# A change to a kernel

A Trainium2 kernel in raw Bass. Each change is traced through the code before it is run; then its result is given, and at the end why.

## The inputs

From the reference program:

~~~python
kernel_name = 'mk_cond_resid_d1_seqx_r4_8c6c49'
_drawn_inputs = setup_inputs
def setup_inputs(seed: int=0):
    np.random.seed(seed)
    _w = jnp.asarray
    def _rec_inputs():
        import jax
        import jax.numpy as jnp
        _rk = jax.random.key(seed)
        x = -0.0002928 + 1 * jax.random.normal(jax.random.fold_in(_rk, 1), (64, 64, 256), jnp.float32)
        _lenS = 64 - jax.random.randint(jax.random.fold_in(_rk, 7), (64,), 0, max(1, 64 // 4) + 1, jnp.int32)
        _lenS2 = 64 - jax.random.randint(jax.random.fold_in(_rk, 8), (64,), 0, max(1, 64 // 4) + 1, jnp.int32)
        cond_256 = -0.106481 + 1.03144 * jax.random.normal(jax.random.fold_in(_rk, 11), (64, 64), jnp.float32)
        return (x, cond_256)
    x, cond_256 = _rec_inputs()
    def _L0_cond_setup():
        import jax, jax.numpy as jnp
        import numpy as np
        TOP_K = 2
        EPS = 1e-06
        B, S, H, G, E, M = (2, 512, 256, 64, 8, 512)
        key = jax.random.key(seed)
        ks = jax.random.split(key, 16)
        s_h = 1.0 / np.sqrt(H)
        s_g = 1.0 / np.sqrt(G)
        s_m = 1.0 / np.sqrt(M)
        return {'x': jax.random.normal(ks[0], (B, S, H), jnp.float32), 'genre_embed': jax.random.normal(ks[1], (B, 1, G), jnp.float32), 'rms_w': jnp.ones((H,), jnp.float32), 'wg_W': jax.random.normal(ks[2], (H, E), jnp.float32) * s_h, 'wg_b': jnp.zeros((E,), jnp.float32), 'gg_W': jax.random.normal(ks[3], (G, E), jnp.float32) * s_g, 'gg_b': jnp.zeros((E,), jnp.float32), 'W1': jax.random.normal(ks[4], (E, H, M), jnp.float32) * s_h, 'b1': jnp.zeros((E, M), jnp.float32), 'W2': jax.random.normal(ks[5], (E, M, M), jnp.float32) * s_m, 'b2': jnp.zeros((E, M), jnp.float32), 'W3': jax.random.normal(ks[6], (E, M, H), jnp.float32) * s_m, 'b3': jnp.zeros((E, H), jnp.float32)}
    _L0_cond_all = _L0_cond_setup()
    _L0_cond_in = {k: v for k, v in _L0_cond_all.items() if k in ('rms_w', 'wg_W', 'wg_b', 'gg_W', 'gg_b', 'W1', 'b1', 'W2', 'b2', 'W3', 'b3')}
    del _L0_cond_all
    return {'x': x, 'cond_256': cond_256, 'L0_cond_rms_w': _L0_cond_in['rms_w'], 'L0_cond_wg_W': _L0_cond_in['wg_W'], 'L0_cond_wg_b': _L0_cond_in['wg_b'], 'L0_cond_gg_W': _L0_cond_in['gg_W'], 'L0_cond_gg_b': _L0_cond_in['gg_b'], 'L0_cond_W1': _L0_cond_in['W1'], 'L0_cond_b1': _L0_cond_in['b1'], 'L0_cond_W2': _L0_cond_in['W2'], 'L0_cond_b2': _L0_cond_in['b2'], 'L0_cond_W3': _L0_cond_in['W3'], 'L0_cond_b3': _L0_cond_in['b3']}
def setup_inputs(seed=0):
    import zlib
    import numpy as np
    out = dict(_drawn_inputs(seed))
    spreads = {'L0_cond_rms_w': (1.0, 0.2),
     'L0_cond_wg_b': (0.0, 0.1),
     'L0_cond_gg_b': (0.0, 0.1),
     'L0_cond_b1': (0.0, 0.32),
     'L0_cond_b2': (0.0, 0.1),
     'L0_cond_b3': (0.0, 0.1)}
    factors = {}
    for name, (base, spread) in spreads.items():
        noise = np.random.default_rng([zlib.crc32(name.encode()), seed]).standard_normal(out[name].shape)
        drawn = base * np.exp(spread * noise) if base else spread * noise
        out[name] = jnp.asarray(drawn.astype(out[name].dtype))
    for name, factor in factors.items():
        out[name] = (out[name] * factor).astype(out[name].dtype)
    return out
~~~

## The kernel

This version passes the check below. Parts that the changes do not touch are left out, as marked.

~~~python
from contextlib import ExitStack
import concourse.bass as bass
from concourse import mybir
ALU = mybir.AluOpType
ACT = mybir.ActivationFunctionType
AX = mybir.AxisListType
RED = bass.bass_isa.ReduceOp
F32 = mybir.dt.float32
F16 = mybir.dt.float16
I32 = mybir.dt.int32
U32 = mybir.dt.uint32
P = 128
E = 8
H = 256
M = 512
N = 4096
J = N // P
G = 64
KH = H // P
KM = M // P
T = 256
SUB = T // P
TILES = (2 * N - E) // T + E
COLS = TILES * SUB
MAXT = N // T
RING = 3
GROUPS = TILES // RING
assert TILES % RING == 0
CHUNK = 2048
CHUNKS = 2 * E
WE = 2 * CHUNK
W1_AT, W3_AT, W2_AT = 0, KH * M, KH * M + KM * H
STAGES = 3
PRM = 12 + H
TOP_LOG = 15
WSCALE = float(2.0 ** 14)
EPS = 1e-6
# ... lines 38 to 50 stand in the diff
    with ExitStack() as ctx:
        def sb(name, shape, dt):
            return ctx.enter_context(nc.sbuf_tensor(name, shape, dt))
        def sem(name):
            return ctx.enter_context(nc.semaphore(name))
        w_hi = sb("w_hi", [P, E * WE], F16)
        w_lo = sb("w_lo", [P, E * WE], F16)
        stage = sb("stage", [P, STAGES, CHUNK], F32)
        prm = sb("prm", [P, E, PRM], F32)
        area = sb("area", [P, J * H], F32)
        ident = sb("ident", [P, P], F32)
        tab_from = sb("tab_from", [P, COLS], I32)
        tab_to = sb("tab_to", [P, COLS], I32)
        tab_w = sb("tab_w", [P, COLS], F32)
        etile = sb("etile", [P, TILES], I32)
        cfrom = sb("cfrom", [P, RING, SUB], I32)
# ... lines 67 to 73 stand in the diff
        packed = sb("packed", [P, KH + KH * E + 2 * E * KM], F32)
        rmsw = packed[:, 0:KH]
        wg_in = packed[:, KH:KH + KH * E].rearrange("p (k e) -> p k e", k=KH)
        bias_in = packed[:, KH + KH * E:].rearrange("p (e c) -> p e c", e=E)
        wgs = sb("wgs", [P, KH, E], F32)
        cond_g = sb("cond_g", [G + 2, P + E], F32)
        cond_s, ggw_s = cond_g[:, 0:P], cond_g[:, P:P + E]
        sel_f = sb("sel_f", [P, 64], F32)
        ssq = sb("ssq", [P, J], F32)
        var = sb("var", [P, J], F32)[:, :]
        rstd = sb("rstd", [P, J], F32)[:, :]
        wsq = sb("wsq", [P, CHUNKS, 2], F32)
        fsq = sb("fsq", [P, CHUNKS, 2], F32)
        fpow = sb("fpow", [P, CHUNKS, 2], F32)
        expo = sb("expo", [P, E, 5], I32)
        scale = sb("scale", [P, E, 5], F32)
        inv_scale = sb("inv_scale", [P, E, 5], F32)
# ... lines 91 to 96 stand in the diff
        k_tile = sb("k_tile", [P, MAXT], F32)
        i_tile = sb("i_tile", [P, TILES], F32)
        part, whole = small[:, 0, :], small[:, 1, :]
        xmax, xmax_all = small[:, 2, 0:1], small[:, 3, 0:1]
# ... lines 101 to 107 stand in the diff
            return area[:, at[0] - cols:at[0]]
        h1_32, h2_32 = take(KM * T), take(KM * T)
        h1_hi, h1_lo, h2_hi, h2_lo = (take(KM * T // 2).bitcast(F16) for _ in range(4))
        xg = take(RING * SUB * H).rearrange("p (s u h) -> p s u h", s=RING, u=SUB)
        xt_hi, xt_lo = (take(KH * T // 2).bitcast(F16) for _ in range(2))
        y32 = take(SUB * H)
        yb = take(RING * SUB * H).rearrange("p (s u h) -> p s u h", s=RING, u=SUB)
# ... lines 115 to 121 stand in the diff
        cmp_n = take(E * MAXT)
# ... lines 123 to 130 stand in the diff
        wt = take(2 * J)
        wt_h = take(2 * J)
# ... lines 133 to 139 stand in the diff
        assert at[0] <= J * H
        def chunk_scale(q, a):
            which = 2 if q % 2 else a
            return scale[:, q // 2, which:which + 1]
# ... lines 144 to 149 stand in the diff
            return ap.rearrange("p (e j) -> p j e", e=E)
        def over_j(ap):
            return ap.unsqueeze(2).to_broadcast([P, E, J])
        def over_e(ap):
# ... lines 154 to 160 stand in the diff
        s_const = sem("s_const")
        s_cid = sem("s_cid")
        s_small = sem("s_small")
        s_x = [sem(f"s_x{c}") for c in range(4)]
        s_w = [sem(f"s_w{c}") for c in range(STAGES)]
        s_out0 = sem("s_out0")
        s_b3 = sem("s_b3")
# ... lines 168 to 174 stand in the diff
        s_wsq = sem("s_wsq")
        s_pool = sem("s_pool")
        s_wsc = sem("s_wsc")
        s_whi = sem("s_whi")
        s_low_p = sem("s_low_p")
        s_low_v = sem("s_low_v")
        s_dve = sem("s_dve")
        s_diff = sem("s_diff")
        s_exp = sem("s_exp")
        s_sel = sem("s_sel")
        s_cnt = sem("s_cnt")
        s_hot = sem("s_hot")
# ... lines 187 to 192 stand in the diff
        s_prm = sem("s_prm")
        s_cw = sem("s_cw")
        s_xg = [sem(f"s_xg{s}") for s in range(RING)]
# ... lines 196 to 204 left out
        s_h2h = sem("s_h2h")
        s_h2 = sem("s_h2")
        s_l3 = sem("s_l3")
# ... lines 208 to 223 stand in the diff
            sp.dma_start(packed[:, :], small_in).then_inc(s_small, 16)
            for c in range(4):
                js = J // 4
                sp.dma_start(area[:, c * js * H:(c + 1) * js * H],
                             x.rearrange("(p j) h -> p (j h)", p=P)[:, c * js * H:(c + 1) * js * H])\
                  .then_inc(s_x[c], 16)
            for q in range(CHUNKS):
# ... lines 231 to 233 left out
                if q == STAGES - 1:
                    sp.dma_start(prm[:, :, 12:PRM], b3.unsqueeze(0).to_broadcast([P, E, H])).then_inc(s_b3, 16)
                if q == EARLY + STAGES - 1:
                    sp.dma_start(out, x).then_inc(s_out0, 16)
        @block.gpsimd
        def _(pool):
            chain = [0]
            def link(ins):
                chain[0] += 1
                ins.then_inc(s_pool, 1)
                pool.wait_ge(s_pool, chain[0])
            link(pool.memset(ident[:, :], 0.0))
            pool.affine_select(out=ident[:, :], in_=ident[:, :], compare_op=ALU.not_equal, fill=1.0,
# ... lines 247 to 254 stand in the diff
            pool.iota(iota_c[:, :], pattern=[[1, COLS]], base=0, channel_multiplier=0,
                      allow_small_or_imprecise_dtypes=True).then_inc(s_const, 1)
            pool.iota(rank[:, :], pattern=[[-1, E]], base=E, channel_multiplier=0,
                      allow_small_or_imprecise_dtypes=True).then_inc(s_const, 1)
            def power_of_two(to, exponent, value):
                link(pool.tensor_scalar(exponent, value.bitcast(I32), 2.0 ** -MANT, BIAS + 50.0, ALU.mult, ALU.min))
                return pool.tensor_scalar(to.bitcast(I32), exponent, float(TOP_LOG), 2.0 ** MANT, ALU.add, ALU.mult)
            def inverse(to, exponent):
                return pool.tensor_scalar(to.bitcast(I32), exponent, -2.0 ** MANT,
                                          (2.0 * BIAS - TOP_LOG) * 2.0 ** MANT, ALU.mult, ALU.add)
            def weight_scales(q):
                e, to, w = q // 2, 2 * (q % 2), 2 - q % 2
                pool.wait_ge(s_wsq, 2 * q + 2)
                link(pool.partition_all_reduce(fsq[:, q, :], wsq[:, q, :], P, RED.add))
                if q % 2:
                    link(pool.tensor_tensor(fsq[:, q, 0:1], fsq[:, q, 0:1], fsq[:, q, 1:2], ALU.add))
                link(pool.tensor_tensor(fpow[:, q, 0:w], fsq[:, q, 0:w], halves[:, 0:w], ALU.pow))
                power_of_two(scale[:, e, to:to + w], expo[:, e, to:to + w], fpow[:, q, 0:w]).then_inc(s_wsc, 1)
            pool.iota(tokv[:, :], pattern=[[1, J]], base=-N // 2, channel_multiplier=J,
                      allow_small_or_imprecise_dtypes=True).then_inc(s_const, 1)
            pool.iota(k_tile[:, :], pattern=[[T, MAXT]], base=0, channel_multiplier=0,
                      allow_small_or_imprecise_dtypes=True).then_inc(s_const, 1)
            pool.iota(i_tile[:, :], pattern=[[1, TILES]], base=0, channel_multiplier=0,
                      allow_small_or_imprecise_dtypes=True).then_inc(s_const, 1)
            def parameters(first, n):
                es = slice(first, first + n)
                one, two = bound[:, es, 0], bound[:, es, 1]
                w1_sq, w2_sq = fsq[:, 2 * first:2 * (first + n):2, 0], fsq[:, 2 * first + 1:2 * (first + n):2, 0]
                link(pool.tensor_scalar(one, w1_sq, xmax4, None, ALU.mult))
                link(pool.tensor_tensor(one, one, whole[:, es], ALU.add))
                link(pool.tensor_tensor(two, one, w2_sq, ALU.mult))
                link(pool.tensor_tensor(two, two, whole[:, E + first:E + first + n], ALU.add))
                link(pool.tensor_tensor(bpow[:, es, :].rearrange("p e c -> p (e c)"),
                                        bound[:, es, :].rearrange("p e c -> p (e c)"), halves[:, 0:2 * n], ALU.pow))
                link(power_of_two(scale[:, es, 3:5], expo[:, es, 3:5], bpow[:, es, :]))
                link(inverse(inv_scale[:, es, :], expo[:, es, :]))
                c1, c2, c3 = (prm[:, es, c] for c in range(3))
                s1, s3, s2, sh1, sh2 = (scale[:, es, c] for c in range(5))
                inv_s1, inv_s3, inv_s2, inv_sh1, inv_sh2 = (inv_scale[:, es, c] for c in range(5))
                pool.tensor_scalar(c1, sh1, inv_sx, None, ALU.mult)
                pool.tensor_tensor(c2, sh2, inv_sh1, ALU.mult)
                pool.tensor_tensor(c3, inv_sh2, inv_s3, ALU.mult)
                for at, sh in ((4, sh1), (8, sh2)):
                    bias = prm[:, es, at:at + 4]
                    link(pool.tensor_tensor(bias, bias, sh.unsqueeze(2).to_broadcast([P, n, 4]), ALU.mult))
                pool.tensor_tensor(c1, c1, inv_s1, ALU.mult)
                return pool.tensor_tensor(c2, c2, inv_s2, ALU.mult)
            def low_parts(q):
                for a in range(2):
                    if by_gpsimd(q, a):
                        at_w = q * CHUNK + a * HALF
                        pool.wait_ge(s_whi, 2 * q + a + 1)
                        pool.tensor_tensor(w_lo[:, at_w:at_w + HALF], stage[:, q % STAGES, a * HALF:(a + 1) * HALF],
                                           w_hi[:, at_w:at_w + HALF], ALU.subtract).then_inc(s_low_p, 1)
            for c in range(4):
                pool.wait_ge(s_var, c + 1)
                js = slice(c * J // 4, (c + 1) * J // 4)
                pool.tensor_tensor(rstd[:, js], var[:, js], halves[:, js], ALU.pow).then_inc(s_pow, 1)
            for q in range(EARLY):
                weight_scales(q)
                if q == 0:
                    pool.wait_ge(s_norm, 1)
                    link(pool.partition_all_reduce(xmax_all, xmax, P, RED.max))
                    link(pool.partition_all_reduce(whole, part, P, RED.add))
                    link(pool.tensor_tensor(xpow, xmax_all, halves[:, 0:1], ALU.pow))
                    link(pool.tensor_scalar(xmax4, xmax_all, 4.0, None, ALU.mult))
# ... lines 321 to 332 stand in the diff
                pool.wait_ge(s_idx, copied)
                pool.sem_inc(s_own, 1)
                for u in range(SUB):
# ... lines 336 to 339 left out
            def copy_parameters(i, s):
                e = pool.value_load(etile[0:1, bass.ds(i, 1)], min_val=0, max_val=E - 1)
                pool.tensor_copy(cprm[:, s, :], prm[:, :, :].rearrange("p e c -> p (e c)")
                                 [:, bass.ds(e * PRM, PRM)]).then_inc(s_prm, 1)
            def add_rows(i, s):
                for u in range(SUB):
                    pool.indirect_dma_start(
                        out=out, out_offset=bass.IndirectOffsetOnAxis(ap=cto[:, s, u:u + 1].bitcast(U32), axis=0),
                        in_=yb[:, s, u, :], in_offset=None, bounds_check=N - 1, oob_is_err=False,
                        compute_op=ALU.add,
# ... lines 350 to 355 stand in the diff
                    copy_columns(cfrom[:, s, :], tab_from, i + 3, s_idx)
                    gather(i + 3, s, RING + 2 * i + 2)
# ... lines 358 to 367 stand in the diff
                pool.sem_inc(s_own, 1)
                if not first:
                    pool.wait_ge(s_add, i * SUB * 16)
                    pool.sem_inc(s_own, 1)
# ... lines 372 to 386 stand in the diff
            for s in range(RING):
                i = TILES - RING + s
                step(i, s, next2=i + 2 < TILES, next3=False)
            pool.wait_ge(s_add, TILES * SUB * 16)
        @block.scalar
        def _(act):
# ... lines 393 to 398 left out
            def squares(q):
                act.wait_ge(s_w[q % STAGES], 16 * (q // STAGES + 1))
                for a in range(2):
                    act.activation(unread(q * CHUNK + a * HALF, HALF), stage[:, q % STAGES, a * HALF:(a + 1) * HALF], ACT.Square,
                                   accum_out=wsq[:, q, a:a + 1]).then_inc(s_wsq, 1)
            def high_parts(q):
                act.wait_ge(s_wsc, q + 1)
                for a in range(2):
                    half = stage[:, q % STAGES, a * HALF:(a + 1) * HALF]
                    ins = act.activation(w_hi[:, q * CHUNK + a * HALF:q * CHUNK + (a + 1) * HALF], half, ACT.Copy,
                                         scale=chunk_scale(q, a))
                    if by_gpsimd(q, a):
                        ins = act.activation(half, half, ACT.Copy, scale=chunk_scale(q, a))
                    ins.then_inc(s_whi, 1)
            for q in range(EARLY):
# ... lines 414 to 416 left out
                if q == EXP_AFTER:
                    act.wait_ge(s_diff, 1)
                    act.activation(ex, cand_ex, ACT.Exp).then_inc(s_exp, 1)
            high_parts(EARLY - 1)
            squares(EARLY)
# ... lines 422 to 441 left out
            def step(i, s, late=None, next1=True, next2=True):
                activate(i, s, 1)
                if next1:
                    activate(i + 1, (s + 1) % RING, 0)
                if next2:
                    x_high(i + 2)
                if late is not None:
                    high_parts(late)
                    if late + 1 < CHUNKS:
                        squares(late + 1)
                weigh(i, s)
            act.wait_ge(s_tab, 1)
            act.wait_ge(s_sx, 1)
            act.sem_inc(s_y, 1)
            x_high(0)
# ... lines 457 to 463 stand in the diff
            for s in range(RING):
                i = TILES - RING + s
                step(i, s, next1=i + 1 < TILES, next2=i + 2 < TILES)
        @block.vector
        def _(dve):
            chain = [0]
            def link(ins):
                chain[0] += 1
                ins.then_inc(s_dve, 1)
                dve.wait_ge(s_dve, chain[0])
            def low_parts(q):
                for a in range(2):
                    if not by_gpsimd(q, a):
                        at_w = q * CHUNK + a * HALF
                        dve.wait_ge(s_whi, 2 * q + a + 1)
                        dve.scalar_tensor_tensor(
# ... lines 480 to 485 stand in the diff
            ins.then_inc(s_wgs, 1)
            dve.tensor_copy(prm[:, :, 4:12], bias_in)
            bsq = sel_f[:, 0:64].rearrange("p (l e c) -> p l e c", l=2, e=E)
            link(dve.tensor_tensor(bsq, bias_in.rearrange("p e (l c) -> p l e c", l=2),
                                   bias_in.rearrange("p e (l c) -> p l e c", l=2), ALU.mult))
            link(dve.tensor_reduce(part.rearrange("p (l e) -> p l e", l=2), bsq, AX.X, ALU.add))
            dve.tensor_scalar(part[:, 0:E], part[:, 0:E], 4.0, None, ALU.mult)
            link(dve.tensor_scalar(part[:, E:], part[:, E:], 2.0, None, ALU.mult))
            def variances(c):
# ... lines 495 to 523 stand in the diff
                link(dve.tensor_tensor(ej(cand), ej(cand), over_j(rank[:, :]), ALU.mult))
                link(dve.tensor_reduce(best, je(cand), AX.X, ALU.max))
                link(dve.tensor_tensor(ej(onehot), ej(cand), over_e(best), ALU.is_equal))
            pick(gate, m1, oh1, r1)
            link(dve.scalar_tensor_tensor(second, oh1, -3e38, gate, ALU.mult, ALU.add))
            pick(second, m2, oh2, r1)
            dve.tensor_tensor(cand_ex[:, 0:E * J].rearrange("p (e j) -> p e j", e=E), ej(gate), over_e(m1),
# ... lines 531 to 568 stand in the diff
            link(dve.tensor_scalar(wt[:, 0:J], rs, WSCALE, None, ALU.mult))
            link(dve.tensor_tensor(wt[:, J:2 * J], ex[:, E * J:], wt[:, 0:J], ALU.mult))
            link(dve.tensor_copy(values[:, :, 1], wt))
            link(dve.tensor_copy(wt_h, values[:, :, 1]))
            link(dve.tensor_tensor(values[:, :, 2], wt, wt_h, ALU.subtract))
            for b in range(2 * J // BATCH):
# ... lines 575 to 577 left out
                dve.tensor_tensor(hot_r[:, b % 2], iota_r[:, :].unsqueeze(1).to_broadcast([P, BATCH, P]),
                                  row16[:, ns].unsqueeze(2).to_broadcast([P, BATCH, P]), ALU.is_equal)
                link(dve.tensor_tensor(hot_c[:, b % 2], iota_c[:, :].unsqueeze(1).to_broadcast([P, BATCH, COLS]),
                                       col16[:, ns].unsqueeze(2).to_broadcast([P, BATCH, COLS]), ALU.is_equal))
# ... lines 582 to 600 stand in the diff
            def split(i, layer):
                full, half_done, signal = ((s_h1f, s_h1h, s_h1), (s_h2f, s_h2h, s_h2))[layer]
                h, hi, lo = ((h1_32, h1_hi, h1_lo), (h2_32, h2_hi, h2_lo))[layer]
                for b in range(2):
# ... lines 605 to 608 left out
                    dve.tensor_tensor(lo[:, cols], h[:, cols], hi[:, cols], ALU.subtract).then_inc(signal, 1)
            def finish(i, slot):
                dve.wait_ge(s_l3, i + 1)
                dve.wait_ge(s_y, 2 * i + 1)
                dve.scalar_tensor_tensor(
                    y32.rearrange("p (u h) -> p u h", u=SUB), ps_y[:, :].rearrange("p (u h) -> p u h", u=SUB),
                    cprm[:, slot, 2:3], cprm[:, slot, 12:PRM].unsqueeze(1).to_broadcast([P, SUB, H]),
                    ALU.mult, ALU.add).then_inc(s_y32, 1)
            def step(i, s, late=None, next1=True, next2=True):
                split(i, 1)
                if next1:
                    split(i + 1, 0)
                if next2:
                    x_low(i + 2)
                if late is not None:
                    low_parts(late)
                finish(i, s)
            dve.wait_ge(s_sx, 1)
            dve.sem_inc(s_y32, 1)
            x_low(0)
# ... lines 629 to 635 stand in the diff
            for s in range(RING):
                i = TILES - RING + s
                step(i, s, next1=i + 1 < TILES, next2=i + 2 < TILES)
        @block.tensor
        def _(pe):
            def transposes(jq):
                if jq % 2 == 0:
                    pe.wait_ge(s_x[jq // 2], 16)
                for k in range(KH):
                    u = KH * jq + k
                    if u >= 4:
                        pe.wait_ge(s_xts, u - 3)
                    for d in range(4):
                        ins = nc.tensor.transpose(bank[u % 4][:, d * P:(d + 1) * P],
# ... lines 650 to 674 stand in the diff
                for n in range(BATCH):
                    ins = nc.tensor.matmul(ps_slots, hot_r[:, b % 2, n, :], hot_q[:, b % 2, n].rearrange("p v c -> p (v c)"),
                                           start=(b == 0 and n == 0), stop=(b == 2 * J // BATCH - 1 and n == BATCH - 1))
                ins.then_inc(s_inv, 1)
            def transpose_x(i, slot, turn):
# ... lines 680 to 682 left out
                for k in range(KH):
                    for u in range(SUB):
                        ins = nc.tensor.transpose(ps_x[:, k * T + u * P:k * T + (u + 1) * P],
                                                  xg[:, slot, u, k * P:(k + 1) * P], ident[:, :])
                ins.then_inc(s_xp, 1)
            def weights_at(i):
                return pe.value_load(etile[0:1, bass.ds(i, 1)], min_val=0, max_val=E - 1) * WE
            def layer(w, first, chunks, parts, banks, signal):
                hi, lo = parts
                for m in range(KM):
                    for k in range(chunks):
                        at_w = first + k * M + m * P
                        cols = slice(k * T, (k + 1) * T)
                        for n, (wp, xp) in enumerate(((w_hi, hi), (w_hi, lo), (w_lo, hi))):
                            ins = nc.tensor.matmul(
                                banks[m // 2][:, (m % 2) * T:(m % 2 + 1) * T], wp[:, bass.ds(w + at_w, P)],
                                xp[:, cols], start=(k == 0 and n == 0), stop=(k == chunks - 1 and n == 2))
                    if m % 2:
                        ins.then_inc(signal, 1)
            def layer1(i, w):
# ... lines 703 to 705 left out
                layer(w, W1_AT, KH, (xt_hi, xt_lo), ps_h[0], s_l1)
# ... lines 707 to 709 left out
            def layer3(i, w):
                pe.wait_ge(s_h2, 2 * i + 2)
                pe.wait_ge(s_y32, i + 1)
                for u in range(SUB):
                    for k in range(KM):
                        cols = slice(k * T + u * P, k * T + (u + 1) * P)
                        for n, (hp, wp) in enumerate(((h2_hi, w_hi), (h2_hi, w_lo), (h2_lo, w_hi))):
                            ins = nc.tensor.matmul(
# ... lines 718 to 720 left out
                ins.then_inc(s_l3, 1)
            def step(i, s, turn, next1=True, next2=True):
                w = weights_at(i)
                layer2(i, w)
                if next1:
                    layer1(i + 1, weights_at(i + 1))
                if next2:
                    transpose_x(i + 2, (s + 2) % RING, turn + (s + 2) // RING + 1)
                layer3(i, w)
            pe.wait_ge(s_tab, 1)
# ... lines 731 to 733 left out
            for i in range(PEELED):
                step(i, i % RING, i // RING)
            wait_lows(pe, CHUNKS - 1)
            with pe.Fori(PEELED // RING, GROUPS - 1, 1) as g:
                for s in range(RING):
                    step(g * RING + s, s, g)
            for s in range(RING):
                i = TILES - RING + s
                step(i, s, GROUPS - 1, next1=i + 1 < TILES, next2=i + 2 < TILES)
def kernel(x, cond_256, L0_cond_rms_w, L0_cond_wg_W, L0_cond_wg_b, L0_cond_gg_W, L0_cond_gg_b,
# ... lines 744 to 755 left out
    x_rows = x.reshape(N, H)
    packed = np.concatenate([
        np.asarray(L0_cond_rms_w).reshape(KH, P).T,
        np.asarray(L0_cond_wg_W).reshape(KH, P, E).transpose(1, 0, 2).reshape(P, -1),
# ... lines 760 to 774 left out
~~~

## The check

Each version is built for the chip and then run in the instruction-level simulator with its race detector on. The run must end, and the outputs must be finite and agree with the reference within bounds. A version can fail by a data race, a semaphore race, a deadlock, NaN or inf, wrong values, a read of memory that it has not written, or a refusal by the build. The simulator fills memory that was never written with NaN and refuses most reads of bytes that still belong to an earlier tile.

## Change 1, to the kernel above

~~~diff
--- before.py
+++ after.py
@@ -38,13 +38,16 @@
 FAR = 1 << 20
 BATCH = 8
 HALF = CHUNK // 2
-EARLY = 10
-PEELED = CHUNKS - EARLY
-assert PEELED % RING == 0 and EARLY % 2 == 0 and all(2 * e + 1 < EARLY or 2 * e + 1 - EARLY <= e - 2 for e in range(E))
-SHARED = 4
-EXP_AFTER = 5
-CHUNKS_AT = {b: (SHARED + b,) for b in range(EARLY - SHARED)}
+EARLY = 12
+PEELED = 2 * RING
+assert EARLY % 2 == 0 and CHUNKS - EARLY < PEELED
+assert all(2 * e + 1 < EARLY or 2 * e + 1 - EARLY <= e - 2 for e in range(E))
+SHARED, MINE = 4, 10
+EXP_AFTER = 3
+BATCH_CHUNKS = {b: SHARED + b for b in range(MINE - SHARED)}
+LATE = {i: EARLY + i for i in range(CHUNKS - EARLY)}
 BIAS, MANT = 127, 23
+VARIANCES_AT = (1, 3, 4, 5)
 XT = 4
 Q4 = J // 4
 def build_moe(nc, x, small_in, cond_in, weights, b3, out):
@@ -67,7 +70,7 @@
         cto = sb("cto", [P, RING, SUB], I32)
         cw = sb("cw", [P, RING, SUB], F32)
         cprm = sb("cprm", [P, RING, PRM], F32)
-        before = sb("before", [P, P], F16)
+        behind = sb("behind", [P, P], F16)
         ones16 = sb("ones16", [P, P], F16)
         iota_r = sb("iota_r", [P, P], F16)
         iota_c = sb("iota_c", [P, COLS], F16)
@@ -91,6 +94,9 @@
         bound = sb("bound", [P, E, 2], F32)
         bpow = sb("bpow", [P, E, 2], F32)
         halves = sb("halves", [P, J], F32)
+        restart = sb("restart", [P, E * J], F32)
+        values = sb("values", [P, 2 * J, 3], F16)
+        rs_tmp = sb("rs_tmp", [P, J], F32)[:, :]
         rank = sb("rank", [P, E], F32)
         small = sb("small", [P, 7, 16], F32)
         tokv = sb("tokv", [P, J], F32)
@@ -101,7 +107,7 @@
         xmax4, xpow, xexpo = small[:, 3, 1:2], small[:, 4, 2:3], small[:, 4, 3:4].bitcast(I32)
         sx, inv_sx = small[:, 4, 0:1], small[:, 4, 1:2]
         ntile, tend = small[:, 5, 0:E], small[:, 5, E:2 * E]
-        ones8 = small[:, 6, 0:E]
+        ones8, genre = small[:, 6, 0:E], small[:, 6, E:2 * E]
         at = [0]
         def take(cols):
             at[0] += cols
@@ -115,7 +121,7 @@
         assert at[0] == J * H
         x_sb = area[:, :].rearrange("p (j h) -> p j h", j=J)
         at[0] = 0
-        gate, cand, oh1, oh2, total, upto, restart = (take(E * J) for _ in range(7))
+        gate, cand, oh1, oh2, upto = (take(E * J) for _ in range(5))
         second = take(E * J)
         ex = take(E * J + J)
         sel16 = take(E * J // 2).bitcast(F16)
@@ -123,8 +129,7 @@
         cmp_t = take(TILES * E)
         et_f = take(TILES)
         cand_ex = take(E * J + J)
-        tmp, m1, m2, r1, rs = (take(J) for _ in range(5))
-        genre = take(E)
+        m1, m2, r1, rs = (take(J) for _ in range(4))
         slot_f = take(2 * J)
         slot_i = take(2 * J).bitcast(I32)
         part_i = take(2 * J).bitcast(I32)
@@ -133,7 +138,7 @@
         code, pad, pos_f = take(COLS), take(COLS), take(COLS)
         wsum = take(COLS)
         col16, row16 = take(J).bitcast(F16), take(J).bitcast(F16)
-        values = take(3 * J).bitcast(F16).rearrange("p (n v) -> p n v", v=3)
+        pairs = area[:, at[0]:at[0] + 2 * E * J]
         hot_c = take(BATCH * COLS).bitcast(F16).rearrange("p (r n c) -> p r n c", r=2, n=BATCH)
         hot_r = take(BATCH * P).bitcast(F16).rearrange("p (r n c) -> p r n c", r=2, n=BATCH)
         hot_q = take(3 * BATCH * COLS).bitcast(F16).rearrange("p (r n v c) -> p r n v c", r=2, n=BATCH, v=3)
@@ -144,6 +149,7 @@
         def unread(first, n):
             return w_lo[:, first:first + n].bitcast(mybir.dt.bfloat16)
         xT = w_hi[:, E * WE - XT * 4 * 2 * P:].bitcast(F32).rearrange("p (r c) -> p r c", r=XT)
+        gates_t = w_lo[0:E, 8 * CHUNK:8 * CHUNK + 2 * N].bitcast(F32)
         def ej(ap):
             return ap.rearrange("p (e j) -> p e j", e=E)
         def je(ap):
@@ -154,7 +160,7 @@
             return ap.unsqueeze(1).to_broadcast([P, E, J])
         bank = [ctx.enter_context(nc.psum_tensor(f"bank{b}", [P, 512], F32)) for b in range(7)]
         ps_gate, ps_genre = bank[6][:, 0:E * J], bank[6][:, E * J:E * J + E]
-        ps_before, ps_total = bank[4][:, 0:E * J], bank[4][:, E * J:2 * E * J]
+        ps_behind, ps_total = bank[4][:, 0:E * J], bank[4][:, E * J:2 * E * J]
         ps_slots = bank[3][:, 0:3 * COLS]
         ps_h = [[bank[0], bank[1]], [bank[2], bank[3]]]
         ps_x, ps_y = bank[4], bank[5]
@@ -168,7 +174,10 @@
         s_wgs = sem("s_wgs")
         s_xtp = sem("s_xtp")
         s_xts = sem("s_xts")
+        s_genre = sem("s_genre")
         s_gmm = sem("s_gmm")
+        s_gts = sem("s_gts")
+        s_gate = sem("s_gate")
         s_ssq = sem("s_ssq")
         s_var = sem("s_var")
         s_pow = sem("s_pow")
@@ -187,6 +196,7 @@
         s_inv = sem("s_inv")
         s_norm = sem("s_norm")
         s_sx = sem("s_sx")
+        s_from = sem("s_from")
         s_tab = sem("s_tab")
         s_own = sem("s_own")
         s_idx = sem("s_idx")
@@ -208,16 +218,16 @@
         s_y32 = sem("s_y32")
         s_y = sem("s_y")
         s_add = sem("s_add")
+        def by_gpsimd(q, a):
+            return q < SHARED or (q < MINE and a == 0)
         def lows(q):
-            shared = min(max(q + 1 - SHARED, 0), EARLY - SHARED)
-            return 2 * min(q + 1, SHARED) + shared, shared + 2 * max(q + 1 - EARLY, 0)
+            by_pool = sum(by_gpsimd(c, a) for c in range(q + 1) for a in range(2))
+            return by_pool, 2 * (q + 1) - by_pool
         def wait_lows(engine, q):
             by_pool, by_dve = lows(q)
             engine.wait_ge(s_low_p, by_pool)
             if by_dve:
                 engine.wait_ge(s_low_v, by_dve)
-        def by_gpsimd(q, a):
-            return q < SHARED or (q < EARLY and a == 0)
         block = ctx.enter_context(nc.Block())
         @block.sync
         def _(sp):
@@ -247,8 +257,8 @@
                                base=0, pattern=[[-1, P]], channel_multiplier=1).then_inc(s_cid, 1)
             link(pool.memset(halves[:, :], -0.5))
             pool.memset(ones16[:, :], 1.0).then_inc(s_const, 1)
-            link(pool.memset(before[:, :], 1.0))
-            pool.affine_select(out=before[:, :], in_=before[:, :], compare_op=ALU.is_gt, fill=0.0,
+            link(pool.memset(behind[:, :], 0.0))
+            pool.affine_select(out=behind[:, :], in_=behind[:, :], compare_op=ALU.is_gt, fill=-1.0,
                                base=0, pattern=[[1, P]], channel_multiplier=-1).then_inc(s_const, 1)
             pool.iota(iota_r[:, :], pattern=[[1, P]], base=0, channel_multiplier=0,
                       allow_small_or_imprecise_dtypes=True).then_inc(s_const, 1)
@@ -321,12 +331,10 @@
                     link(power_of_two(sx, xexpo, xpow))
                     link(inverse(inv_sx, xexpo))
                     pool.memset(prm[:, :, 3:4], 0.0).then_inc(s_sx, 1)
-                else:
+                elif q <= MINE:
                     low_parts(q - 1)
-            low_parts(EARLY - 1)
-            link(parameters(0, EARLY // 2))
-            pool.wait_ge(s_tab, 1)
-            pool.wait_ge(s_b3, 16)
+                if q == EARLY - 2:
+                    parameters(0, EARLY // 2 - 1)
             def copy_columns(to, table, i, signal):
                 pool.tensor_copy(to, table[:, bass.ds(i * SUB, SUB)]).then_inc(signal, 1)
             def gather(i, s, copied):
@@ -350,6 +358,8 @@
                     ).then_inc(s_add, 16)
             def step(i, s, first=False, late=None, next2=True, next3=True):
                 s2 = (s + 2) % RING
+                if late is not None:
+                    weight_scales(late)
                 copy_columns(cto[:, s, :], tab_to, i, s_idx)
                 if next3:
                     pool.wait_ge(s_xp, i + 1)
@@ -358,10 +368,8 @@
                 else:
                     last = TILES - RING
                     pool.wait_ge(s_idx, RING + 2 * last + (i - last) + 1)
-                if late is not None:
-                    weight_scales(late)
-                    if late % 2:
-                        link(parameters(late // 2, 1))
+                if late is not None and late % 2:
+                    link(parameters(late // 2, 1))
                 if next2:
                     copy_parameters(i + 2, s2)
                 pool.wait_ge(s_y, 2 * i + 3)
@@ -372,15 +380,19 @@
                 if next2:
                     copy_columns(cw[:, s2, :], tab_w, i + 2, s_cw)
                 add_rows(i, s)
+            pool.wait_ge(s_from, 1)
             for i in range(RING):
                 copy_columns(cfrom[:, i, :], tab_from, i, s_idx)
                 gather(i, i, i + 1)
+            pool.wait_ge(s_tab, 1)
+            pool.wait_ge(s_b3, 16)
+            link(parameters(EARLY // 2 - 1, 1))
             for i in range(2):
                 copy_parameters(i, i)
                 copy_columns(cw[:, i, :], tab_w, i, s_cw)
             pool.wait_ge(s_out0, 16)
             for i in range(PEELED):
-                step(i, i % RING, first=(i == 0), late=EARLY + i)
+                step(i, i % RING, first=(i == 0), late=LATE.get(i))
             with pool.Fori(PEELED // RING, GROUPS - 1, 1) as g:
                 for s in range(RING):
                     step(g * RING + s, s)
@@ -457,7 +469,7 @@
             activate(0, 0, 0)
             x_high(1)
             for i in range(PEELED):
-                step(i, i % RING, late=EARLY + i)
+                step(i, i % RING, late=LATE.get(i))
             with act.Fori(PEELED // RING, GROUPS - 1, 1) as g:
                 for s in range(RING):
                     step(g * RING + s, s)
@@ -480,6 +492,13 @@
                             w_lo[:, at_w:at_w + HALF], stage[:, q % STAGES, a * HALF:(a + 1) * HALF],
                             chunk_scale(q, a), w_hi[:, at_w:at_w + HALF], ALU.mult, ALU.subtract)\
                             .then_inc(s_low_v, 1)
+            dve.memset(ones8, 1.0)
+            link(dve.memset(restart[:, :], 1.0))
+            link(dve.memset(ej(restart[:, :])[:, :, 0:1], 0.0))
+            dve.wait_ge(s_const, 8)
+            link(dve.tensor_scalar(tokv[P // 2:P, :], tokv[P // 2:P, :], 1.0, None, ALU.add))
+            for k in range(2):
+                dve.tensor_copy(values[:, k * J:(k + 1) * J, 0], tokv[:, :])
             dve.wait_ge(s_small, 2 * 16)
             for k in range(KH):
                 ins = dve.tensor_scalar(wgs[:, k, :], wg_in[:, k, :], rmsw[:, k:k + 1], None, ALU.mult)
@@ -495,29 +514,34 @@
                 js = slice(c * J // 4, (c + 1) * J // 4)
                 dve.wait_ge(s_ssq, (c + 1) * J // 4)
                 dve.tensor_scalar(var[:, js], ssq[:, js], 1.0 / H, EPS, ALU.mult, ALU.add).then_inc(s_var, 1)
+            def newton():
+                dve.wait_ge(s_pow, 4)
+                link(dve.tensor_tensor(rs_tmp, rstd, rstd, ALU.mult))
+                link(dve.tensor_tensor(rs_tmp, rs_tmp, var, ALU.mult))
+                link(dve.tensor_scalar(rs_tmp, rs_tmp, -0.5, 1.5, ALU.mult, ALU.add))
+                link(dve.tensor_tensor(rstd, rstd, rs_tmp, ALU.mult))
+            def gates_out(jq):
+                dve.wait_ge(s_gmm, 2 * jq + 2)
+                dve.tensor_copy(gates_t[:, jq * 4 * P:(jq + 1) * 4 * P], bank[4 + jq % 2][0:E, :]).then_inc(s_gts, 1)
             for jq in range(Q4):
                 for k in range(KH):
                     u = KH * jq + k
                     dve.wait_ge(s_xtp, u + 1)
                     if u >= XT:
-                        dve.wait_ge(s_gmm, (u - XT) // KH + 1)
+                        dve.wait_ge(s_gmm, u - XT + 1)
                     dve.tensor_copy(xT[:, u % XT, :], bank[u % 4][:, :]).then_inc(s_xts, 1)
-                if jq >= 3 and jq % 2:
-                    variances((jq - 3) // 2)
-            variances(3)
+                if jq >= 1:
+                    gates_out(jq - 1)
+                if jq in VARIANCES_AT:
+                    variances(VARIANCES_AT.index(jq))
             dve.tensor_reduce(xmax, ssq[:, :], AX.X, ALU.max).then_inc(s_norm, 1)
-            dve.wait_ge(s_gmm, Q4 + 1)
-            dve.wait_ge(s_pow, 4)
-            dve.wait_ge(s_pow, 4)
-            link(dve.tensor_tensor(tmp, rstd, rstd, ALU.mult))
-            link(dve.tensor_tensor(tmp, tmp, var, ALU.mult))
-            link(dve.tensor_scalar(tmp, tmp, -0.5, 1.5, ALU.mult, ALU.add))
-            link(dve.tensor_tensor(rstd, rstd, tmp, ALU.mult))
+            dve.wait_ge(s_genre, 1)
+            link(dve.tensor_copy(genre, ps_genre))
+            newton()
+            gates_out(Q4 - 1)
+            dve.wait_ge(s_gate, 1)
             link(dve.tensor_tensor(ej(gate), ps_gate.rearrange("p (j e) -> p e j", e=E), over_e(rstd), ALU.mult))
-            link(dve.tensor_copy(genre, ps_genre))
             link(dve.tensor_tensor(ej(gate), ej(gate), over_j(genre), ALU.add))
-            dve.wait_ge(s_const, 8)
-            link(dve.tensor_scalar(tokv[P // 2:P, :], tokv[P // 2:P, :], 1.0, None, ALU.add))
             def pick(scores, top, onehot, best):
                 link(dve.tensor_reduce(top, je(scores), AX.X, ALU.max))
                 link(dve.tensor_tensor(ej(cand), ej(scores), over_e(top), ALU.is_equal))
@@ -531,38 +555,28 @@
                               ALU.subtract)
             dve.tensor_tensor(cand_ex[:, E * J:], m2, m1, ALU.subtract).then_inc(s_diff, 1)
             dve.tensor_tensor(sel16, oh1, oh2, ALU.add).then_inc(s_sel, 1)
-            link(dve.memset(restart, 1.0))
-            link(dve.memset(ej(restart)[:, :, 0:1], 0.0))
             dve.wait_ge(s_cnt, 1)
-            link(dve.tensor_copy(total, ps_total))
-            link(dve.tensor_tensor_scan(upto, restart, total, 0.0, ALU.mult, ALU.add))
+            link(dve.tensor_tensor_scan(upto, restart[:, :], ps_total, 0.0, ALU.mult, ALU.add))
             count = ej(upto)[:, :, J - 1:J]
             link(dve.tensor_tensor(cmp_n.rearrange("p (e k) -> p e k", e=E), count.to_broadcast([P, E, MAXT]),
                                    k_tile[:, :].unsqueeze(1).to_broadcast([P, E, MAXT]), ALU.is_gt))
             link(dve.tensor_reduce(ntile, cmp_n.rearrange("p (e k) -> p e k", e=E), AX.X, ALU.add))
             link(dve.tensor_scalar(ntile, ntile, 1.0, None, ALU.max))
-            link(dve.memset(ones8, 1.0))
             link(dve.tensor_tensor_scan(tend, ones8, ntile, 0.0, ALU.mult, ALU.add))
-            link(dve.tensor_tensor(cmp_t.rearrange("p (i e) -> p i e", e=E),
-                                   i_tile[:, :].unsqueeze(2).to_broadcast([P, TILES, E]),
-                                   tend.unsqueeze(1).to_broadcast([P, TILES, E]), ALU.is_ge))
-            link(dve.tensor_reduce(et_f, cmp_t.rearrange("p (i e) -> p i e", e=E), AX.X, ALU.add))
-            link(dve.tensor_scalar(etile[:, :], et_f, float(E - 1), None, ALU.min))
             link(dve.tensor_tensor(ntile, tend, ntile, ALU.subtract))
             link(dve.tensor_scalar(ntile, ntile, float(T), None, ALU.mult))
-            link(dve.tensor_tensor(upto, upto, total, ALU.subtract))
-            link(dve.tensor_tensor(upto, upto, ps_before, ALU.add))
+            link(dve.tensor_tensor(upto, upto, ps_behind, ALU.add))
             link(dve.tensor_tensor(ej(upto), ej(upto), over_j(ntile), ALU.add))
-            for k, oh in enumerate((oh1, oh2)):
-                link(dve.tensor_tensor(cand, oh, upto, ALU.mult))
-                link(dve.tensor_reduce(slot_f[:, k * J:(k + 1) * J], je(cand), AX.X, ALU.add))
+            both = area[:, 2 * E * J:4 * E * J].rearrange("p (k c) -> p k c", k=2)
+            link(dve.tensor_tensor(pairs.rearrange("p (k c) -> p k c", k=2), both,
+                                   upto.unsqueeze(1).to_broadcast([P, 2, E * J]), ALU.mult))
+            link(dve.tensor_reduce(slot_f.rearrange("p (k j) -> p k j", k=2),
+                                   pairs.rearrange("p (k e j) -> p k j e", k=2, e=E), AX.X, ALU.add))
             link(dve.tensor_copy(slot_i, slot_f))
-            link(dve.tensor_scalar(part_i, slot_i, P - 1, None, ALU.bitwise_and))
-            link(dve.tensor_copy(row16, part_i))
+            dve.tensor_scalar(part_i, slot_i, P - 1, None, ALU.bitwise_and)
             link(dve.tensor_scalar(slot_i, slot_i, P.bit_length() - 1, None, ALU.logical_shift_right))
+            dve.tensor_copy(row16, part_i)
             link(dve.tensor_copy(col16, slot_i))
-            for k in range(2):
-                dve.tensor_copy(values[:, k * J:(k + 1) * J, 0], tokv[:, :])
             dve.wait_ge(s_exp, 1)
             link(dve.tensor_reduce(rs, je(ex[:, 0:E * J]), AX.X, ALU.add))
             link(dve.reciprocal(rs, rs))
@@ -582,19 +596,26 @@
                 ins = dve.tensor_tensor(hot_q[:, b % 2], hot_c[:, b % 2].unsqueeze(2).to_broadcast([P, BATCH, 3, COLS]),
                                         values[:, ns, :].unsqueeze(3).to_broadcast([P, BATCH, 3, COLS]), ALU.mult)
                 ins.then_inc(s_hot, 1)
-                for q in CHUNKS_AT.get(b, ()):
-                    low_parts(q)
+                if b in BATCH_CHUNKS:
+                    low_parts(BATCH_CHUNKS[b])
+            link(dve.tensor_tensor(cmp_t.rearrange("p (i e) -> p i e", e=E),
+                                   i_tile[:, :].unsqueeze(2).to_broadcast([P, TILES, E]),
+                                   tend.unsqueeze(1).to_broadcast([P, TILES, E]), ALU.is_ge))
+            link(dve.tensor_reduce(et_f, cmp_t.rearrange("p (i e) -> p i e", e=E), AX.X, ALU.add))
+            link(dve.tensor_scalar(etile[:, :], et_f, float(E - 1), None, ALU.min))
             dve.wait_ge(s_inv, 2 * J // BATCH)
             inv = ps_slots.rearrange("p (v c) -> p v c", v=3)
-            link(dve.tensor_copy(code, inv[:, 0, :]))
-            link(dve.tensor_scalar(pos_f, code, 0.0, None, ALU.is_gt))
-            link(dve.tensor_scalar(pad, code, 0.0, float(FAR), ALU.is_equal, ALU.mult))
-            link(dve.scalar_tensor_tensor(code, code, float(N // 2), pos_f, ALU.add, ALU.subtract))
-            dve.tensor_copy(tab_from[:, :], code)
+            link(dve.tensor_scalar(pos_f, inv[:, 0, :], 0.0, None, ALU.is_gt))
+            link(dve.scalar_tensor_tensor(code, inv[:, 0, :], float(N // 2), pos_f, ALU.add, ALU.subtract))
+            link(dve.tensor_copy(tab_from[:, :], code))
+            dve.sem_inc(s_from, 1)
+            link(dve.tensor_scalar(pad, inv[:, 0, :], 0.0, float(FAR), ALU.is_equal, ALU.mult))
             dve.tensor_tensor(tab_to[:, :], code, pad, ALU.add)
             link(dve.tensor_copy(wsum, inv[:, 2, :]))
             link(dve.tensor_tensor(wsum, wsum, inv[:, 1, :], ALU.add))
             dve.tensor_scalar(tab_w[:, :], wsum, 1.0 / WSCALE, None, ALU.mult).then_inc(s_tab, 1)
+            for q in range(MINE, EARLY):
+                low_parts(q)
             def x_low(i):
                 dve.wait_ge(s_xhi, i + 1)
                 dve.scalar_tensor_tensor(xt_lo, ps_x[:, :], sx, xt_hi, ALU.mult, ALU.subtract).then_inc(s_xs, 1)
@@ -629,7 +650,7 @@
             split(0, 0)
             x_low(1)
             for i in range(PEELED):
-                step(i, i % RING, late=EARLY + i)
+                step(i, i % RING, late=LATE.get(i))
             with dve.Fori(PEELED // RING, GROUPS - 1, 1) as g:
                 for s in range(RING):
                     step(g * RING + s, s)
@@ -650,25 +671,34 @@
                                                   x_sb[:, 4 * jq + d, k * P:(k + 1) * P], ident[:, :])
                     ins.then_inc(s_xtp, 1)
             def gates(jq):
-                pe.wait_ge(s_xts, KH * (jq + 1))
-                for d in range(4):
-                    j = 4 * jq + d
-                    for k in range(KH):
-                        ins = nc.tensor.matmul(ps_gate[:, j * E:(j + 1) * E],
-                                               xT[:, (KH * jq + k) % XT, d * P:(d + 1) * P], wgs[:, k, :],
-                                               start=(k == 0), stop=(k == KH - 1))
-                ins.then_inc(s_gmm, 1)
+                if jq >= 2:
+                    pe.wait_ge(s_gts, jq - 1)
+                for k in range(KH):
+                    u = KH * jq + k
+                    pe.wait_ge(s_xts, u + 1)
+                    nc.tensor.matmul(bank[4 + jq % 2][0:E, :], wgs[:, k, :], xT[:, u % XT, :],
+                                     start=(k == 0), stop=(k == KH - 1)).then_inc(s_gmm, 1)
+            def gates_back(jq):
+                pe.wait_ge(s_gts, jq + 1)
+                for j in range(4 * jq, 4 * jq + 4):
+                    ins = nc.tensor.transpose(ps_gate[:, j * E:(j + 1) * E], gates_t[:, j * P:(j + 1) * P],
+                                              ident[0:E, 0:E])
+                return ins
             pe.wait_ge(s_cid, 1)
             transposes(0)
             pe.wait_ge(s_wgs, 1)
+            nc.tensor.matmul(ps_genre, cond_s, ggw_s, start=True, stop=True).then_inc(s_genre, 1)
             for jq in range(1, Q4):
                 transposes(jq)
                 gates(jq - 1)
+                if jq >= 2:
+                    gates_back(jq - 2)
             gates(Q4 - 1)
-            nc.tensor.matmul(ps_genre, cond_s, ggw_s, start=True, stop=True).then_inc(s_gmm, 1)
+            gates_back(Q4 - 2)
+            gates_back(Q4 - 1).then_inc(s_gate, 1)
             pe.wait_ge(s_const, 8)
             pe.wait_ge(s_sel, 1)
-            nc.tensor.matmul(ps_before, before[:, :], sel16, start=True, stop=True)
+            nc.tensor.matmul(ps_behind, behind[:, :], sel16, start=True, stop=True)
             nc.tensor.matmul(ps_total, ones16[:, :], sel16, start=True, stop=True).then_inc(s_cnt, 1)
             for b in range(2 * J // BATCH):
                 pe.wait_ge(s_hot, b + 1)
~~~

### Trace

1. Hunks in order.
- Constants: `EARLY` 10 to 12, `PEELED` 6, `MINE` 10, `EXP_AFTER` 3, `LATE` {0:12..3:15}, `VARIANCES_AT`.
- `before` becomes `behind`; `restart`, `values`, `rs_tmp` get own tensors; `genre` moves to `small`.
- `area` loses `total`, `restart`, `tmp`, `genre`, `values`; `pairs` aliases `hot_c` onward.
- `gates_t`: fp32 view of `w_lo[0:E]` from `8 * CHUNK`.
- `ps_behind` renamed; semaphores `s_genre`, `s_gts`, `s_gate`, `s_from`.
- `lows` counted from `by_gpsimd`.
- Pool: `behind` pattern; `parameters(0, 5)` unlinked at q = 10; `weight_scales(late)` first in `step`; gathers behind `s_from`.
- ScalarE, VectorE, Pool: `late=LATE.get(i)`.
- VectorE: constants hoisted; `newton`, `gates_out`; slot arithmetic; `etile` later; tables read from PSUM; `low_parts(10)`, `low_parts(11)`.
- TensorE: `gates` into banks 4/5, `gates_back` into `ps_gate`, genre matmul first.

2. Constants. TILES = 8184 // 256 + 8 = 39, GROUPS 13, COLS 78. 16 − 12 = 4 < 6. Second assert: e = 6 gives 1 <= 4, e = 7 gives 3 <= 5. Both hold.

3. Space. `w_hi`, `w_lo` 65536 bytes each, `stage` 24576, `prm` 8576, `area` 32768, `cprm` 3216: 200208. Smaller printed tensors: `ident` 512, three tables 936, `etile` 156, `cfrom`/`cto`/`cw` 72, `behind`/`ones16`/`iota_r` 768, `iota_c` 156, `packed` 328, `wgs` 64, `cond_g` 544, `sel_f` 256, `ssq`/`var`/`rstd` 384, `wsq`/`fsq`/`fpow` 384, three scale tensors 480, `bound`/`bpow` 128, `halves` 128, `rank` 32, `small` 448, `tokv` 128, `k_tile` 64, `i_tile` 156: 6124. New: 1024 + 384 + 128 = 1536. Total 207868 against about 212992, 5124 spare before padding. It fits. In `area`, `pairs` needs 512 columns; `hot_c` alone has 624.

4. Does `gates_t` collide with `w_lo` users? It covers fp16 columns 16384..24575, chunks 8..11, on partitions 0..7. `squares(q)` dumps at `unread(q * CHUNK + a * HALF, HALF)`, so `squares(8)` writes there. The ScalarE loop body (lines 414 to 416) is left out, but `EXP_AFTER` = 3 places `act.wait_ge(s_diff, 1)` in trip 3, before trip 8. `s_diff` comes from VectorE after `dve.wait_ge(s_gate, 1)`, and `s_gate` from the last `gates_back` transpose. So the dump of chunk 8 follows the last read of `gates_t`. Pool's `low_parts(8)` waits on `s_whi` 17, later again. The `ssq` squares are in left-out lines 393 to 398; their dump address is not printed.

5. Gate handshake. TensorE order: `transposes(jq)`, `gates(jq-1)`, `gates_back(jq-2)`. jq = 1: `gates(0)` needs `s_xts` 1, 2; VectorE copies u = 0, 1 after `s_xtp`. jq = 2: `transposes(2)` u = 4, 5 need `s_xts` 1, 2; `gates(1)` needs 3, 4; `gates_back(0)` needs `s_gts` 1, from `gates_out(0)` after `s_gmm` 2. VectorE copy u = 4 overwrites `xT` slot 0 after `s_gmm` 1, the matmul that read u = 0. `gates(2)` rewrites bank 4 after `s_gts` 1. Last: `gates(7)` waits `s_gts` 6, `gates_out(7)` waits `s_gmm` 16, `gates_back(7)` waits `s_gts` 8. No cycle. `variances(0)` at jq = 1 waits only on ScalarE's `s_ssq`.

6. Shapes. `wgs[:, k, :]` [128, 8] stationary, `xT` slot [128, 512] moving, output [8, 512] fp32, one bank. Transpose of `gates_t[:, j*P:(j+1)*P]` [8, 128] with `ident[0:E, 0:E]` gives [128, 8]. Column block j = 4·jq + d is token j, as `ps_gate.rearrange("p (j e) -> p e j")` expects.

7. Bank 6 now has a new reader early. `ps_gate` and `ps_genre` are both `bank[6]`. VectorE runs `dve.wait_ge(s_genre, 1)` and `link(dve.tensor_copy(genre, ps_genre))` after `gates_out(6)` and before `gates_out(7)`. What orders that read against TensorE's writes into `ps_gate`? VectorE's last waits are `s_gmm` 14 and `s_xtp` 16, that is `gates(6)`, issued in trip jq = 7. TensorE then issues `gates_back(5)` (needs `s_gts` 6, already given), `gates(7)`, and `gates_back(6)`, which needs `s_gts` 7, given by `gates_out(6)` just before. Neither `gates_back(5)` nor `gates_back(6)` is covered by a wait of VectorE, and neither waits on the genre copy. Only `gates_back(7)` is ordered after it, through `s_gts` 8. So eight transposes write bank 6, columns 160..223, all 128 partitions, unordered against a VectorE read of bank 6, columns 256..263, all 128 partitions. The Trainium skill, "PSUM — Partial Sum Buffer", states that two engines on one bank and quadrant collide even at disjoint columns, and that guarding must go by bank, not address. The old code read `ps_genre` only after `dve.wait_ge(s_gmm, Q4 + 1)`, the last bank 6 write; that wait is gone. This is an unguarded bank conflict on every run.

8. Banks 4 and 5. `ps_behind` is written after `pe.wait_ge(s_sel, 1)`, behind all `gates_out`. Both matmuls complete in order, and `s_cnt` precedes VectorE's reads. Each of the scan and the add takes one PSUM input.

9. Slot values. `behind` keeps 0 where column > partition, −1 otherwise, so `ps_behind` = −(count over partitions ≥ m) = before − total, the same as the removed subtract plus add. `both` is columns 512..1023, `oh1` then `oh2` by the `take` order. `pairs` is read under `link` before `hot_c` is written. The unlinked `part_i` and `row16` instructions are followed by a linked one; the VectorE queue is FIFO, and the dependent read comes after that wait.

10. Tables. `s_from` is incremented after the linked copy into `tab_from`. `etile` is linked before `s_tab`. `cmp_t` and `et_f` are not overwritten by tile buffers too early: gathers into `xg` start after `s_from`, after `etile`. `xg` spans columns 4096..5631; `code`, `pad`, `wsum` are still used after `s_from`. Offsets: 1280 + 256 + 288 + 128 + 128 + 312 + 39 + 288 + 128 + 192 + 128 = 3167, then `code` to `wsum` 3167..3478. They lie below 4096, clear of `xg`.

11. Pool. `parameters(0, 5)` at q = 10 reads `fsq` up to chunk 9, linked earlier. Its unlinked last write is followed by the links in `weight_scales(11)`. `parameters(5, 1)` is linked before `copy_parameters`. `low_parts(q - 1)` runs for chunks 0..9. `lows(9)` = (14, 6), `lows(11)` = (14, 10), matching the increments.

12. Late chunks. Chunk 12 loads after chunk 9 is freed, chunk 13 after VectorE's `low_parts(10)`, which needs `high_parts(10)` from the early loop. Step 0: Pool `weight_scales(12)` waits on `squares(12)`, issued before ScalarE's `s_tab` wait; ScalarE `high_parts(12)` follows. Step 3: `parameters(7, 1)` precedes `copy_parameters(5)`; expert 7 starts no earlier than tile 7, as each expert has at least one tile. The waits of TensorE on chunk lows in lines 703 to 709 and 731 to 733 are left out.

13. Weighing. Counts, shapes, space and values close. The one open fault is step 7: the VectorE copy of `ps_genre` out of bank 6 with no ordering against `gates_back(5)` and `gates_back(6)`. The addresses are disjoint, so it shows only as a bank conflict, but the missing order is present on every schedule. The forecast is a data race of the PSUM bank kind.

Verdict before the run: it fails with a data race (chance of passing: 30 in 100).

### Result

The version failed with a data race.

~~~text
PsumBankConflict: PSUM bank conflict (core 0): DVE READ(bank6) and the earlier PE WRITE(bank6) both use PSUM bank 6, partitions 0-31, and nothing orders them: the earlier instruction is PE instruction #103 and engine DVE is only synchronized with PE instructions through #99.
Prior Instruction I-2136 :  PE Matmult out=[dt.float32@bank6_set+184:[[512, 128], [1, 8]]] in=[dt.float32@ident_set:[[128, 8], [1, 8]], dt.float32@w_lo_set+11136:[[16384, 8], [1, 128]]] start_tensor_calc=True stop_tensor_calc=True is_transpose=True tile_size=(32, 128) tile_position=(0, 0) 
Current Instruction I-1483 : DVE TensorCopy wait:S[s_genre]>=1 out=[dt.float32@small_set+104:[[112, 128], [1, 8]]] in=[dt.float32@bank6_set+256:[[512, 128], [1, 8]]]  update:S[s_dve]++1
~~~

## Trying a fix

Step 7 found it. The DVE read at `bank6_set+256` is the `genre` copy. PE #103, at `bank6_set+184`, is the j = 23 transpose, last of `gates_back(5)`; `s_gmm` 14 covers DVE only through #99. The copy belongs behind `s_gate`, which also covers `gates_back(6)`.

~~~diff
--- before.py
+++ after.py
@@ -536,9 +536,9 @@
                     variances(VARIANCES_AT.index(jq))
             dve.tensor_reduce(xmax, ssq[:, :], AX.X, ALU.max).then_inc(s_norm, 1)
-            dve.wait_ge(s_genre, 1)
-            link(dve.tensor_copy(genre, ps_genre))
             newton()
             gates_out(Q4 - 1)
+            dve.wait_ge(s_genre, 1)
             dve.wait_ge(s_gate, 1)
+            link(dve.tensor_copy(genre, ps_genre))
             link(dve.tensor_tensor(ej(gate), ps_gate.rearrange("p (j e) -> p e j", e=E), over_e(rstd), ALU.mult))
             link(dve.tensor_tensor(ej(gate), ej(gate), over_j(genre), ALU.add))
~~~

`s_gate` rises on the last transpose, after the genre matmul and every other write to bank 6, so both VectorE reads of that bank are ordered. No cycle appears: TensorE needs only `gates_out(7)`, which still comes first. Counts and space stay the same. The main risk is a second fault behind the first, likely where the new `gates_t` region or the late chunks meet left-out lines. Chance of passing: 76 in 100.

The patched version passed the check.

The pass confirms that ordering the genre copy behind `s_gate` removes the conflict; the patched version was not run on a chip. It cures the fault and gives up only the copy's overlap with the last gate products and transposes; the kept `s_genre` wait is now redundant. The copy could also stand before `gates_out(0)`, since `gates_back(0)` waits for `s_gts` 1. The pass shows no second fault.

## Why change 1 failed

The rule comes from the Trainium skill, "PSUM — Partial Sum Buffer": two engines on one bank and quadrant need an ordering, even at disjoint columns. Before the change `dve.wait_ge(s_gmm, Q4 + 1)`, on the last write to bank 6, protected both reads. On a chip the harm comes whenever the two overlap in time: that page reports status 1004 and mostly wrong values for colliding readers.

The trace in hindsight. Step 7 decided it, by following VectorE's waits and listing the TensorE writes that they leave uncovered.

Step 4 rested on the left-out ScalarE loop body and the unprinted `ssq` dump address; step 12 rested on left-out lines for TensorE's waits on the lows, and its chunk loads on others. The patched version moves only the genre copy and its wait, so its pass settles these doubts and the space total for the simulator check. Step 10 omitted that `hot_c`, `hot_r` and `hot_q` (columns 3543..7062) overlap `xg`; the `s_inv` wait ahead of `s_from` closes that. The trace named no second fault.

To carry over. When a change moves a VectorE or ScalarE access to PSUM, drops the wait in front of it, or moves or adds TensorE writes to its bank, list every access by another engine to the same bank and quadrant, not only to the same columns, and check that semaphores order each before or after it.
